# A change to a kernel

A Trainium2 kernel in raw Bass. Each change is traced through the code before it is run; then its result is given, and at the end why.

## The inputs

From the reference program:

~~~python
kernel_name = 'mk_conv_preact_d2_conv_nhwc128_r4_1607e8'
~~~

The reference program's inputs, by name, type and shape:

~~~text
x: float32 [1, 96, 96, 32]
L0_conv_mask: float32 [1, 96, 96]
L0_conv_ln_gamma: float32 [32]
L0_conv_ln_beta: float32 [32]
L0_conv_w_bias: float32 [4, 32]
L0_conv_wq: float32 [4, 32, 32]
L0_conv_wk: float32 [4, 32, 32]
L0_conv_wv: float32 [4, 32, 32]
L0_conv_wg: float32 [4, 32, 32]
L0_conv_bg: float32 [4, 32]
L0_conv_wo: float32 [32, 128]
L0_conv_bo: float32 [32]
L1_conv_mask: float32 [1, 96, 96]
L1_conv_ln_in_w: float32 [32]
L1_conv_ln_in_b: float32 [32]
L1_conv_a_g_w: float32 [32, 32]
L1_conv_a_g_b: float32 [32]
L1_conv_a_p_w: float32 [32, 32]
L1_conv_a_p_b: float32 [32]
L1_conv_b_g_w: float32 [32, 32]
L1_conv_b_g_b: float32 [32]
L1_conv_b_p_w: float32 [32, 32]
L1_conv_b_p_b: float32 [32]
L1_conv_g_w: float32 [32, 32]
L1_conv_g_b: float32 [32]
L1_conv_ln_out_w: float32 [32]
L1_conv_ln_out_b: float32 [32]
L1_conv_z_w: float32 [32, 32]
L1_conv_z_b: float32 [32]
~~~

## The kernel

This version passes the check below. Parts that the changes do not touch are left out, as marked.

~~~python
from contextlib import ExitStack
import concourse.bass as bass
from concourse import mybir
N = 96
C = 32
H = 4
HD = H * C
COPIES = 4
P = 128
TOKENS = N * N
GROUP = 4
BLOCKS = N // GROUP
GN = GROUP * N
CHUNKS = 4
CB = BLOCKS // CHUNKS
BODY = 8
SLOTS = 4
GATES = 3
VALUES = 2
PW = (GATES + VALUES) * C
BANK = 512
QUADS = BLOCKS // 4
FIRST_STACK = 4
STORES = 3
EPS = 1e-5
INF = 1e9
def triangle_kernel(nc, x, mask0, gamma0, beta0, w_bias, wq, wk, wv, wg, bg, wo, bo,
# ... lines 28 to 31 left out
    ALU = mybir.AluOpType
    ACT = mybir.ActivationFunctionType
    AX = mybir.AxisListType
    ctx = ExitStack()
    with ctx:
        def sb(name, shape, dt=f32):
            return ctx.enter_context(nc.sbuf_tensor(name, shape, dt))
        def sem(name):
            return ctx.enter_context(nc.semaphore(name))
        xt = sb("xt", [N, BLOCKS, GROUP, C])
        res = sb("res", [N, BLOCKS, GROUP, C])
        work = sb("work", [N, BLOCKS, GROUP, C])
        square = sb("square", [N, BLOCKS, GROUP, C])
        gate_sb = sb("gate_sb", [N, BLOCKS, GROUP, C])
        x_stack = sb("x_stack", [P, GROUP, BLOCKS, N], f32r)
        ident = sb("ident", [P, P])
        ones = sb("ones", [N, N])
        ident_r = sb("ident_r", [P, N], f32r)
        lo_w = sb("lo_w", [P, 1])
        wq_in = sb("wq_in", [C, H, C])
        wk_in = sb("wk_in", [C, H, C])
        wv_in = sb("wv_in", [HD, C])
        wg_in = sb("wg_in", [HD, C])
        wb_in = sb("wb_in", [H, C])
        wo_in = sb("wo_in", [C, HD])
        tri_in = sb("tri_in", [HD, C])
        tri_in2 = sb("tri_in2", [C, C])
        wz_in = sb("wz_in", [C, C])
        bg_col = sb("bg_col", [HD, 1])
        bg_half = sb("bg_half", [HD, 1])
        bo_row = sb("bo_row", [N, C])
        norm_in = sb("norm_in", [6, C])
        norm_wide = sb("norm_wide", [6, C, GROUP])
        gb = sb("gb", [P, 6])
        rows_in = sb("rows_in", [2, PW + C])
        mask_in = sb("mask_in", [N, N])
        mask1_in = sb("mask1_in", [N, N])
        mask_v = sb("mask_v", [N, N])
        mask_parts = sb("mask_parts", [N, 2, N], f32r)
        mask1_t = sb("mask1_t", [N, N])
        w_hi = sb("w_hi", [P, HD], f32r)
        wa_st = sb("wa_st", [P, HD], f32r)
        wv_st = sb("wv_st", [P, HD], f32r)
        wg_st = sb("wg_st", [P, HD], f32r)
        members = sb("members", [P, GROUP])
        wb_diag = sb("wb_diag", [P, H, GROUP])
        w_wide = sb("w_wide", [P, C, GROUP])
        wo_t = sb("wo_t", [HD, C])
        tri_g = sb("tri_g", [P, GROUP, GATES * C])
        tri_v = sb("tri_v", [P, GROUP, VALUES * C])
# ... lines 82 to 85 left out
        ones_r = sb("ones_r", [P, N], f32r)
        part = sb("part", [N, 2, CHUNKS, C])
        total = sb("total", [N, 2, C])
        chan = sb("chan", [N, 6, C])
        tok = sb("tok", [N, 6, BLOCKS, GROUP])
        u_split = sb("u_split", [P, 2, GN], f32r)
        xs = sb("xs", [P, 2, GROUP, N], f32r)
        u_st = sb("u_st", [P, 2, H, GROUP, N], f32r)
        pair_bias = sb("pair_bias", [N, H, N])
        bias_hi = sb("bias_hi", [P, H, N], f32r)
        bias_lo = sb("bias_lo", [P, 2, GROUP, H, N], f32r)
        neg_max = sb("neg_max", [N, BODY, H])
        den = sb("den", [N, BODY, H])
        rden = sb("rden", [N, BODY, H])
        probs = sb("probs", [N, SLOTS, H, N])
        probs_t = sb("probs_t", [P, 2, H, N])
        v_sb = sb("v_sb", [P, 2, GROUP, HD])
        g_sb = sb("g_sb", [HD, 2, GROUP, N])
        o_sb = sb("o_sb", [HD, 2, GROUP, N])
        gates_ab = sb("gates_ab", [N, 2, GROUP, VALUES * C])
        masked = sb("masked", [N, 2, GROUP, VALUES * C])
        SHARED = max(3 * BLOCKS * N, 2 * C * N + BLOCKS * N)
        shared = sb("shared", [P, SHARED])
        x_t = shared[:, 0:BLOCKS * N].rearrange("p (b j) -> p b j", j=N)
        x_parts = shared[:, BLOCKS * N:3 * BLOCKS * N].rearrange("p (t b j) -> p t b j", t=2, j=N)
        ab = shared[0:N, 0:2 * C * N].rearrange("k (t h i) -> k t h i", t=2, h=C)
        zn_t = shared[:, 2 * C * N:2 * C * N + BLOCKS * N].rearrange("p (b j) -> p b j", j=N)
        tn_t = zn_t
        blocks_t = square[:, :, :, :].rearrange("j b f c -> j (b f c)").rearrange("j (b c f) -> j b c f", c=C, f=GROUP)
        tri_t = xt
        mask_flat = gate_sb[C:C + 2 * GROUP].rearrange("p b f c -> p (b f c)")[:, 0:BLOCKS * N].rearrange(
            "p (b k) -> p b k", k=N)
        bias_t = gate_sb[0:GROUP * H].rearrange("p b f c -> p (b f c)")[:, 0:BLOCKS * N].rearrange(
            "p (b j) -> p b j", j=N)
        banks = [ctx.enter_context(nc.psum_tensor(f"bank{n}", [P, BANK], f32)) for n in range(8)]
        bank_uv = banks[0]
        bank_gy = banks[1]
        bank_t = banks[2]
        bank_o = banks[3]
        bank_s = banks[4:8]
        x_loaded = [sem(f"x_loaded{f}") for f in range(GROUP)]
# ... lines 127 to 142 left out
        mask_split = sem("mask_split")
        mask_spread = sem("mask_spread")
        biased = sem("biased")
# ... lines 146 to 157 left out
        stacked_more = sem("stacked_more")
# ... lines 159 to 165 left out
        u_lo = sem("u_lo")
        staged = [sem(f"staged{n}") for n in range(2)]
        v_done = sem("v_done")
        v_ready = sem("v_ready")
        g_done = sem("g_done")
        g_ready = sem("g_ready")
        scores_done = sem("scores_done")
# ... lines 173 to 181 left out
        y_added = sem("y_added")
# ... lines 183 to 193 left out
        def row(v):
            return v.rearrange("(o c) -> o c", o=1)
        def need(eng, s, value):
            if not isinstance(value, int) or value > 0:
                eng.wait_ge(s, value)
        tri_weights = [a_g_w, b_g_w, g_w, a_p_w]
        tri_biases = [a_g_b, b_g_b, g_b, a_p_b, b_p_b, z_b]
        norm_rows = [gamma0, beta0, ln_in_w, ln_in_b, ln_out_w, ln_out_b]
        S_AHEAD, T_BEHIND, PV_BEHIND = 2, 3, 4
        Y_AFTER = 2 * GROUP + 3
        STEPS = N - GROUP + Y_AFTER + 1
        def live(r, m):
            return 0 <= BODY * r + m < N if isinstance(r, int) else True
        def group(r, m):
            return r * (BODY // GROUP) + m // GROUP
        def par(m):
            return (m // GROUP) % 2
        def uses(r, m):
            return r + m // BODY + 1
        def run_steps(eng, step):
            for m in range(BODY):
                step(0, m)
            with eng.Fori(1, N // BODY - 2) as r:
                for m in range(BODY):
                    step(r, m)
            for s in range(N - 2 * BODY, STEPS):
                step(s // BODY, s % BODY)
        BIAS_AFTER = 3
        STAGED = 7
        ZEROED = 4
        WEIGHT_DMAS = 16 * (9 + len(norm_rows))
        WEIGHT2_DMAS = 16 * (3 + len(tri_weights) + len(tri_biases))
        block = ctx.enter_context(nc.Block())
        @block.sync
        def _(sp):
            for f in range(GROUP):
                sp.dma_start(xt[:, :, f, :],
                             x[0, f * BLOCKS:(f + 1) * BLOCKS].rearrange("b j c -> j b c")).then_inc(x_loaded[f], 16)
            for n, v in enumerate(norm_rows):
                sp.dma_start(norm_in[n:n + 1, :], row(v)).then_inc(weights_loaded, 16)
            sp.dma_start(mask1_in[:, :], mask1[0]).then_inc(weights2_loaded, 16)
            sp.dma_start(tri_in2[:, :], b_p_w).then_inc(weights2_loaded, 16)
            sp.dma_start(wz_in[:, :], z_w).then_inc(weights2_loaded, 16)
            for n, w in enumerate(tri_weights):
                sp.dma_start(tri_in[n * C:(n + 1) * C, :], w).then_inc(weights2_loaded, 16)
            for n, v in enumerate(tri_biases):
                sp.dma_start(rows_in[:, n * C:(n + 1) * C], row(v).to_broadcast([2, C])).then_inc(weights2_loaded, 16)
            for t in range(2):
                sp.wait_ge(mask_split, t + 1)
                sp.dma_start(mask_flat[t * GROUP:(t + 1) * GROUP],
                             mask_parts[:, t, :].bitcast(f32)).then_inc(mask_spread, 16)
            def stack(at, blocks, done):
                for k in range(COPIES):
                    sp.dma_start(x_stack[k * C:(k + 1) * C, :, bass.ds(at, blocks), :].bitcast(f32).rearrange("c f b j -> c f (b j)"),
                                 x_parts[:, k % 2, bass.ds(at, blocks), :].rearrange("p b j -> p (b j)")).then_inc(done, 16)
            sp.wait_ge(parts_ready, FIRST_STACK // 4)
            stack(0, FIRST_STACK, stacked)
            sp.wait_ge(bias_copied, QUADS)
            for h in range(H):
                sp.dma_start(pair_bias[:, h, :], bias_t[h * GROUP:(h + 1) * GROUP]).then_inc(bias_spread, 16)
            sp.wait_ge(zeroed, ZEROED)
            def stage(g, p):
                sp.dma_start(xs[:, p].bitcast(f32),
                             x_stack[:, :, bass.ds(g, 1), :].rearrange("p f b j -> p f (b j)").bitcast(f32)
                             ).then_inc(staged[p], 16)
                for t in range(2):
                    sp.dma_start(bias_lo[N + t:N + t + 1, p].bitcast(f32),
                                 mask_flat[t * GROUP:(t + 1) * GROUP, bass.ds(g, 1), :].to_broadcast([GROUP, H, N])
                                 ).then_inc(staged[p], 16)
                for t, split_done in enumerate((u_hi, u_lo)):
                    sp.wait_ge(split_done, g + 1)
                    for k in (2 * t, 2 * t + 1):
                        sp.dma_start(
                            u_st[k * C:(k + 1) * C, p].bitcast(f32).rearrange("c h f k -> c h (f k)"),
                            u_split[:, t].bitcast(f32)).then_inc(staged[p], 16)
            def step_sp(r, m):
                if m % GROUP or not live(r, m + GROUP):
                    return
                g = group(r, m) + 1
                need(sp, scores_done, GROUP * (g - 1))
                stage(g, par(m + GROUP))
                if m == 0 and live(r, BODY + GROUP * (FIRST_STACK - 2)):
                    need(sp, stacked_more, 16 * COPIES * r)
                    stack(2 * r + FIRST_STACK, 2, stacked_more)
            sp.wait_ge(stacked, 16 * COPIES)
            sp.wait_ge(mask_spread, 32)
            stage(0, 0)
            sp.wait_ge(parts_ready, QUADS)
            run_steps(sp, step_sp)
            for n in range(STORES):
                at = slice(n * BLOCKS // STORES, (n + 1) * BLOCKS // STORES)
                sp.wait_ge(out_ready, (n + 1) * QUADS // STORES)
                for f in range(GROUP):
                    sp.dma_start(out[0, f * BLOCKS:(f + 1) * BLOCKS][at].rearrange("b j c -> j b c"),
                                 square[:, at, f, :]).then_inc(stored, 16)
            sp.wait_ge(stored, 16 * STORES * GROUP)
        @block.gpsimd
        def _(pool):
# ... lines 292 to 304 left out
            for n in range(CHUNKS):
                rows = slice(n * CB, (n + 1) * CB)
                pool.tensor_tensor(res[:, rows], xt[:, rows], bo_row[:, None, None, :].to_broadcast([N, CB, GROUP, C]),
                                   ALU.add).then_inc(biased, 1)
            def normalise(r, m):
                if not live(r, m):
                    return
                pool.wait_ge(rden_ready, BODY * r + m + 1)
                pool.tensor_tensor(probs[:, m % SLOTS], probs[:, m % SLOTS],
                                   rden[:, m, :].unsqueeze(2).to_broadcast([N, H, N]),
                                   ALU.mult).then_inc(probs_ready, 1)
            run_steps(pool, normalise)
        @block.scalar
        def _(act):
# ... lines 319 to 325 left out
            act.dma_start(bg_col[:, :], bg.rearrange("h (d o) -> (h d) o", o=1)).then_inc(weights_loaded, 16)
            act.dma_start(bo_row[:, :], row(bo).to_broadcast([N, C])).then_inc(weights_loaded, 16)
            def squares(k):
                need(act, summed, CHUNKS * k)
                for n in range(CHUNKS):
                    act.wait_ge(centered, CHUNKS * k + n + 1)
                    act.activation(square[:, n * CB:(n + 1) * CB], work[:, n * CB:(n + 1) * CB],
                                   ACT.Square).then_inc(squared, 1)
            def roots(k, t):
                act.wait_ge(var_ready, k + 1)
                act.activation(t[:, 2], t[:, 1], ACT.Sqrt).then_inc(root_ready, 1)
            act.wait_ge(weights_loaded, WEIGHT_DMAS)
            act.activation(wq_in[:, :, :], wq_in[:, :, :], ACT.Copy, scale=float(C) ** -0.5).then_inc(wq_scaled, 1)
            for n in range(3):
                act.wait_ge(prep_mm, n + 1)
                need(act, prep_split, n)
                act.activation(w_hi[:, :], banks[n][:, 0:HD], ACT.Copy).then_inc(prep_hi, 1)
            act.activation(w_wide[0:H], wb_in[:, :].unsqueeze(2).to_broadcast([H, C, GROUP]), ACT.Copy)
            act.activation(norm_wide[:, :, :], norm_in[:, :].unsqueeze(2).to_broadcast([6, C, GROUP]),
# ... lines 345 to 372 left out
            for b in range(QUADS + BIAS_AFTER):
# ... lines 374 to 377 left out
                if b >= BIAS_AFTER:
                    q = b - BIAS_AFTER
                    act.wait_ge(bias_mm, q + 1)
                    act.activation(bias_t[:, 4 * q:4 * q + 4, :].rearrange("p b j -> p (b j)"),
                                   banks[4 + q % 4][0:GROUP * H, 0:GN], ACT.Copy).then_inc(bias_copied, 1)
            def high_part(g, before, times):
                act.wait_ge(u_done, g + 1)
                need(act, staged[before], 16 * STAGED * times)
                act.activation(u_split[:, 0], bank_uv[:, 0:GN], ACT.Copy).then_inc(u_hi, 1)
            def step_act(r, m):
                if not live(r, m):
                    return
                s = BODY * r + m
                act.wait_ge(max_ready, s + 1)
                need(act, t_done, s + 1 - SLOTS)
                for h in range(H):
                    e = act.activation(probs[:, m % SLOTS, h], bank_s[m % 4][0:N, h * N:(h + 1) * N],
                                       ACT.Exp, bias=neg_max[:, m, h:h + 1], accum_out=den[:, m, h:h + 1])
                e.then_inc(exp_done, 1)
                if m % GROUP == 2 and live(r, m + 2 * GROUP):
                    high_part(group(r, m) + 2, par(m + GROUP), uses(r, m + GROUP))
                if m % GROUP == 1:
                    g = group(r, m)
                    act.wait_ge(g_done, g + 1)
                    need(act, o_ready, g - 1)
                    act.activation(g_sb[:, par(m)].rearrange("p i q -> p (i q)"), bank_gy[:, 0:GN], ACT.Tanh,
                                   scale=0.5, bias=bg_half[:, 0:1]).then_inc(g_ready, 1)
            high_part(0, 0, 0)
            act.wait_ge(bias_ready, 1)
            for i in range(GROUP):
                act.activation(bias_lo[0:N, 1, i], bias_lo[0:N, 0, 0].bitcast(f32), ACT.Copy).then_inc(bias_copy, 1)
            high_part(1, 0, 1)
            run_steps(act, step_act)
# ... lines 411 to 413 left out
            roots(3, tok)
            for b in range(BLOCKS):
                act.wait_ge(proj_done, 2 * b + 1)
                need(act, ab_ready, b - 1)
                gates = banks[b % 2][0:N, 0:GATES * HD].rearrange("p (f c) -> p f c", f=GROUP)
                act.activation(gates_ab[:, b % 2], gates[:, :, 0:2 * C], ACT.Sigmoid).then_inc(gates_ready, 1)
                act.activation(gate_sb[:, b], gates[:, :, 2 * C:3 * C], ACT.Sigmoid).then_inc(gates_ready, 1)
            for b in range(C // GROUP):
                act.wait_ge(tri_done, b + 1)
# ... lines 423 to 428 left out
        def _(dve):
            chain = [0]
            def link(ins):
                chain[0] += 1
                ins.then_inc(dve_chain, 1)
                dve.wait_ge(dve_chain, chain[0])
            def split(dst, hi, src, lows):
                return dve.scalar_tensor_tensor(dst, hi.bitcast(f32), lows, src, ALU.mult, ALU.add)
# ... lines 437 to 444 left out
            dve.tensor_reduce(members[:, :], ident[:, :].rearrange("p (c f) -> p f c", f=GROUP), AX.X,
                              ALU.add).then_inc(consts_made, 1)
            dve.tensor_scalar(lo_row[:, :], ident[0:2, 1:2], -1.0, None, ALU.mult)
            link(dve.memset(ident_r[N:P, :].bitcast(f32), 0.0))
            dve.memset(ident_r[N:N + 2, :].bitcast(f32), 1.0).then_inc(consts_made, 1)
            def root_of(t, q, k, scale):
                dve.tensor_scalar(t[:, 1], q, scale, EPS, ALU.mult, ALU.add).then_inc(var_ready, 1)
                dve.wait_ge(root_ready, k + 1)
                link(dve.reciprocal(t[:, 3], t[:, 2]))
            def chunk(n):
                return slice(n * CB, (n + 1) * CB)
            def weight_stacks():
                for n, dst in enumerate((wa_st, wv_st, wg_st)):
                    dve.wait_ge(prep_hi, n + 1)
                    to = dst[:, :] if n else dst[:, :].rearrange("p (c h) -> p h c", h=H)
                    at = (lambda v: v) if n else (lambda v: v.rearrange("p (h c) -> p h c", h=H))
                    split(to, at(w_hi[:, :]), at(banks[n][:, 0:HD]), lo_w[:, 0:1]).then_inc(prep_split, 1)
                link(dve.tensor_scalar(mask_v[:, :], mask_in[:, :], -1.0, INF, ALU.add, ALU.mult))
                dve.tensor_copy(mask_parts[:, 0], mask_v[:, :]).then_inc(mask_split, 1)
                dve.wait_ge(mask_split, 1)
                dve.tensor_tensor(mask_parts[:, 1], mask_v[:, :], mask_parts[:, 0].bitcast(f32),
                                  ALU.subtract).then_inc(mask_split, 1)
            def group_norm(src, layer):
                k = 2 * layer
                for n in range(CHUNKS):
                    if layer:
                        at = src[:, chunk(n)].rearrange("p b f c -> p c (b f)")
                    else:
                        dve.wait_ge(x_loaded[n], 16)
                        at = src[:, :, n, :].rearrange("p b c -> p c b")
                    ins = dve.tensor_reduce(part[:, 0, n, :], at, AX.X, ALU.add)
                link(ins)
                dve.tensor_reduce(total[:, 0, :], part[:, 0].rearrange("p n c -> p c n"), AX.X,
                                  ALU.add).then_inc(chan_total, 1)
                if not layer:
                    weight_stacks()
                dve.wait_ge(chan_mm, k + 1)
                link(dve.tensor_scalar(chan[:, 0], bank_s[2][0:N, 0:C], 1.0 / TOKENS, None, ALU.mult))
                for n in range(CHUNKS):
                    dve.tensor_tensor(work[:, chunk(n)], src[:, chunk(n)], over_rows(chan[:, 0, :]),
                                      ALU.subtract).then_inc(centered, 1)
                for n in range(CHUNKS):
                    dve.wait_ge(squared, CHUNKS * k + n + 1)
                    dve.tensor_reduce(part[:, 1, n, :], square[:, chunk(n)].rearrange("p b f c -> p c (b f)"),
                                      AX.X, ALU.add).then_inc(summed, 1)
                dve.wait_ge(summed, CHUNKS * (k + 1))
                dve.tensor_reduce(total[:, 1, :], part[:, 1].rearrange("p n c -> p c n"), AX.X,
                                  ALU.add).then_inc(chan_total, 1)
                dve.wait_ge(chan_mm, k + 2)
                root_of(chan, bank_s[3][0:N, 0:C], k, 1.0 / TOKENS)
                for n in range(CHUNKS):
                    link(dve.tensor_tensor(work[:, chunk(n)], work[:, chunk(n)], over_rows(chan[:, 3, :]), ALU.mult))
            def over_rows(v):
                return v[:, None, None, :].to_broadcast([N, CB, GROUP, C])
            def over_channels(v):
                return v.unsqueeze(3).to_broadcast([N, CB, GROUP, C])
            def layer_norm(src, k):
# ... lines 502 to 506 left out
                for n in range(CHUNKS):
                    dve.wait_ge(squared, CHUNKS * k + n + 1)
                    dve.tensor_reduce(tok[:, 5, chunk(n)], square[:, chunk(n)], AX.X, ALU.add).then_inc(summed, 1)
                dve.wait_ge(summed, CHUNKS * (k + 1))
                root_of(tok, tok[:, 5], k, 1.0 / C)
                for n in range(CHUNKS):
# ... lines 513 to 525 left out
            def low_part(g):
                dve.wait_ge(u_hi, g + 1)
                dve.tensor_tensor(u_split[:, 1], bank_uv[:, 0:GN], u_split[:, 0].bitcast(f32),
                                  ALU.subtract).then_inc(u_lo, 1)
            low_part(0)
            dve.wait_ge(bias_spread, 16 * H)
            dve.wait_ge(zeroed, ZEROED)
            link(dve.tensor_copy(bias_hi[0:N], pair_bias[:, :, :]))
            for i in range(GROUP):
                dve.tensor_tensor(bias_lo[0:N, 0, i], pair_bias[:, :, :], bias_hi[0:N].bitcast(f32),
                                  ALU.subtract).then_inc(bias_ready, 1)
            def minus_max(r, m):
                dve.wait_ge(scores_done, BODY * r + m + 1)
                dve.tensor_reduce(neg_max[:, m % BODY, :],
                                  bank_s[m % 4][0:N, 0:H * N].rearrange("p (h k) -> p h k", h=H),
                                  AX.X, ALU.max, negate=True).then_inc(max_ready, 1)
            def step_dve(r, m):
                s = BODY * r + m
                n = m % GROUP
                if n == 0 and live(r, m - 2 * GROUP):
                    g, p = group(r, m - 2 * GROUP), par(m)
                    dve.wait_ge(pv_done, GROUP * g + GROUP)
                    dve.wait_ge(g_ready, g + 1)
                    dve.scalar_tensor_tensor(o_sb[:, p].rearrange("p i q -> p (i q)"),
                                             g_sb[:, p].rearrange("p i q -> p (i q)"), 1.0, bank_o[:, 0:GN],
                                             ALU.add, ALU.mult).then_inc(o_ready, 1)
                if live(r, m + 1):
                    minus_max(r, m + 1)
                if n == 3 and live(r, m + 2 * GROUP):
                    low_part(group(r, m) + 2)
                if n == 1 and live(r, m):
                    g = group(r, m)
                    dve.wait_ge(v_done, g + 1)
                    need(dve, pv_done, GROUP * g - GROUP)
                    dve.tensor_copy(v_sb[0:N, par(m)].rearrange("p i c -> p (i c)"),
                                    bank_uv[0:N, :]).then_inc(v_ready, 1)
                if live(r, m - T_BEHIND):
                    dve.wait_ge(t_done, s - T_BEHIND + 1)
                    need(dve, pv_done, s - T_BEHIND - 1)
                    dve.tensor_copy(probs_t[0:N, (m - T_BEHIND) % 2].rearrange("p h q -> p (h q)"),
                                    bank_t[0:N, 0:H * N]).then_inc(t_ready, 1)
                if live(r, m - 1):
                    dve.wait_ge(exp_done, s)
                    at = (m - 1) % BODY
                    dve.reciprocal(rden[:, at, :], den[:, at, :]).then_inc(rden_ready, 1)
                if n == 3 and live(r, m - Y_AFTER):
                    g = group(r, m - Y_AFTER)
                    dve.wait_ge(y_done, g + 1)
                    dve.wait_ge(biased, CHUNKS)
                    rows = res[:, bass.ds(g, 1)].rearrange("p b f c -> p (b f c)")
                    dve.tensor_tensor(rows, bank_gy[0:N, GN:BANK], rows, ALU.add).then_inc(y_added, 1)
            low_part(1)
            minus_max(0, 0)
            run_steps(dve, step_dve)
            dve.wait_ge(y_added, BLOCKS)
            group_norm(res, 1)
            layer_norm(work, 3)
            for b in range(QUADS):
                dve.wait_ge(block_t, b + 1)
                dve.tensor_scalar(zn_t[:, 4 * b:4 * b + 4, :].rearrange("p b j -> p (b j)"), banks[b % 4][:, 0:GN],
                                  gb[:, 2:3], gb[:, 3:4], ALU.mult, ALU.add).then_inc(zn_ready, 1)
            dve.wait_ge(prep2_copied, 1)
            for b in range(BLOCKS):
                dve.wait_ge(gates_ready, 2 * b + 1)
                link(dve.tensor_tensor(
# ... lines 591 to 600 left out
            for b in range(QUADS):
                dve.wait_ge(block_t, QUADS + b + 1)
                dve.tensor_scalar(tn_t[:, 4 * b:4 * b + 4, :].rearrange("p b j -> p (b j)"), banks[b % 4][:, 0:GN],
                                  gb[:, 4:5], gb[:, 5:6], ALU.mult, ALU.add).then_inc(tn_ready, 1)
            for b in range(QUADS):
                at = slice(4 * b, 4 * b + 4)
                dve.wait_ge(z_done, b + 1)
                link(dve.tensor_tensor(square[:, at], banks[4 + b % 4][0:N, :].rearrange("p (b f c) -> p b f c", f=GROUP, c=C),
                                       gate_sb[:, at], ALU.mult))
                dve.tensor_tensor(square[:, at], square[:, at], res[:, at], ALU.add).then_inc(out_ready, 1)
        @block.tensor
        def _(pe):
            pe.wait_ge(ident_made, 1)
            def fourfold(bank, at, w, moving):
                for k in range(COPIES):
                    mm = pe.matmul(bank[k * C:(k + 1) * C, at], w, moving, start=True, stop=True)
                return mm
            def wide(w):
                return w.rearrange("p c f -> p (c f)")
            def channel_sums(layer, t):
                pe.wait_ge(chan_total, 2 * layer + t + 1)
                pe.matmul(bank_s[t + 2][0:N, 0:C], ones[:, :], total[:, t, :], start=True, stop=True).then_inc(chan_mm, 1)
            pe.wait_ge(consts_made, 3)
            channel_sums(0, 0)
            pe.wait_ge(weights_loaded, WEIGHT_DMAS)
            pe.wait_ge(wq_scaled, 1)
            for h in range(H):
                mm = fourfold(banks[0], slice(h * C, (h + 1) * C), wk_in[:, h, :], wq_in[:, h, :])
            mm.then_inc(prep_mm, 1)
            fourfold(banks[1], slice(0, HD), wv_in[:, :], ident[:, :]).then_inc(prep_mm, 1)
            fourfold(banks[2], slice(0, HD), wg_in[:, :], ident[:, :]).then_inc(prep_mm, 1)
            pe.wait_ge(widened, 1)
            pe.transpose(banks[3][:, 0:H], wide(w_wide[0:H]), ident[0:H, 0:H])
# ... lines 634 to 636 left out
            def block_transposes(b, done, after, ready):
                pe.wait_ge(normed, CHUNKS * done + (4 * b + 3) // CB + 1)
                need(pe, ready, b - 3)
                for n in range(4):
                    mm = pe.transpose(banks[b % 4][:, n * N:(n + 1) * N],
                                      blocks_t[:, 4 * b + n].rearrange("p c f -> p (c f)"), ident[0:N, 0:N])
                mm.then_inc(after, 1)
            pe.wait_ge(weights2_loaded, WEIGHT2_DMAS)
            pe.wait_ge(prep_split, 3)
            pe.wait_ge(prep_copied, 1)
            for n, (bank, rows) in enumerate(((banks[3], HD), (banks[4], C), (banks[5], C))):
                pe.wait_ge(widened, n + 2)
                pe.transpose(bank[:, 0:rows], wide(w_wide[0:rows]), ident[0:rows, 0:rows]).then_inc(prep2_mm, 1)
            pe.transpose(banks[2][0:N, 0:N], mask1_in[:, :], ident[0:N, 0:N]).then_inc(prep2_mm, 1)
            pe.wait_ge(prep2_copied, 1)
            for b in range(QUADS + BIAS_AFTER - 1):
                if b < QUADS:
                    block_transposes(b, 0, transposed, x_t_ready)
                q = b - BIAS_AFTER + 1
                if q >= 0:
                    pe.wait_ge(x_t_ready, q + 1)
                    need(pe, bias_copied, q - 3)
                    pe.matmul(banks[4 + q % 4][0:GROUP * H, 0:GN], wb_diag[:, :, :].rearrange("p h f -> p (h f)"),
                              x_t[:, 4 * q:4 * q + 4, :].rearrange("p b j -> p (b j)"),
                              start=True, stop=True).then_inc(bias_mm, 1)
            def u_projection(g):
                need(pe, u_lo, g)
                need(pe, v_ready, g - 1)
                pe.matmul(bank_uv[:, 0:GN], wa_st[:, :], x_stack[:, :, bass.ds(g, 1), :].rearrange("p f b j -> p f (b j)"),
                          start=True, stop=True).then_inc(u_done, 1)
            def scores_of(r, m):
                g, p, i = group(r, m), par(m), m % GROUP
                if i == 0:
                    pe.wait_ge(staged[p], 16 * STAGED * uses(r, m))
                need(pe, exp_done, BODY * r + m - 3)
                scores = bank_s[m % 4][0:N, 0:H * N]
                pe.matmul(scores, xs[:, p, i, :], u_st[:, p, :, i, :], start=True, stop=False)
                pe.matmul(scores, ident_r[:, :], bias_hi[:, :, :].rearrange("p h k -> p (h k)"),
                          start=False, stop=False)
                pe.matmul(scores, ident_r[:, :], bias_lo[:, p, i].rearrange("p h k -> p (h k)"),
                          start=False, stop=True).then_inc(scores_done, 1)
            def step_pe(r, m):
                s = BODY * r + m
                n = m % GROUP
                if live(r, m + S_AHEAD):
                    scores_of(r, m + S_AHEAD)
                if live(r, m) and n == 0:
                    g, p = group(r, m), par(m)
                    need(pe, g_ready, g)
                    if live(r, m + 3 - GROUP - Y_AFTER):
                        pe.wait_ge(y_added, group(r, m + 3 - GROUP - Y_AFTER) + 1)
                    pe.matmul(bank_gy[:, 0:GN], wg_st[:, :], xs[:, p].rearrange("p i q -> p (i q)"),
                              start=True, stop=True).then_inc(g_done, 1)
                    pe.wait_ge(u_lo, min(g + 2, BLOCKS) if isinstance(r, int) else g + 2)
                    for i in range(GROUP):
                        mm = pe.matmul(bank_uv[0:N, i * HD:(i + 1) * HD], xs[:, p, i, :], wv_st[:, :],
                                       start=True, stop=True)
                    mm.then_inc(v_done, 1)
                if live(r, m - T_BEHIND):
                    pe.wait_ge(probs_ready, s - T_BEHIND + 1)
                    need(pe, t_ready, s - T_BEHIND)
                    for h in range(H):
                        mm = pe.transpose(bank_t[0:N, h * N:(h + 1) * N], probs[:, (m - T_BEHIND) % SLOTS, h, :],
                                          ident[0:N, 0:N])
                    mm.then_inc(t_done, 1)
                if n == 2 and live(r, m + 2 * GROUP):
                    need(pe, stacked_more, 16 * COPIES * r)
                    u_projection(group(r, m) + 2)
                if n == 3 and live(r, m - Y_AFTER):
                    g, p = group(r, m - Y_AFTER), par(m - Y_AFTER)
                    pe.wait_ge(o_ready, g + 1)
                    pe.wait_ge(g_ready, min(group(r, m) + 1, BLOCKS) if isinstance(r, int) else group(r, m) + 1)
                    for i in range(GROUP):
                        mm = pe.matmul(bank_gy[0:N, GN + i * C:GN + (i + 1) * C], o_sb[:, p, i, :], wo_t[:, :],
                                       start=True, stop=True)
                    mm.then_inc(y_done, 1)
                if live(r, m - PV_BEHIND):
                    j = m - PV_BEHIND
                    g, p, i = group(r, j), par(j), j % GROUP
                    pe.wait_ge(t_ready, s - PV_BEHIND + 1)
                    if i == 0:
                        pe.wait_ge(v_ready, g + 1)
                        need(pe, o_ready, g)
                    for h in range(H):
                        mm = pe.matmul(bank_o[h * C:(h + 1) * C, i * N:(i + 1) * N],
                                       v_sb[:, p, i, h * C:(h + 1) * C], probs_t[:, j % 2, h, :],
                                       start=True, stop=True)
                    mm.then_inc(pv_done, 1)
            pe.wait_ge(stacked, 16 * COPIES)
            u_projection(0)
            pe.wait_ge(zeroed, ZEROED)
            pe.wait_ge(bias_ready, GROUP)
            pe.wait_ge(bias_copy, GROUP)
            u_projection(1)
            for m in range(S_AHEAD):
                scores_of(0, m)
# ... lines 733 to 735 left out
            for b in range(QUADS):
                block_transposes(b, 1, block_t, zn_ready)
            pe.wait_ge(zn_ready, QUADS)
            pe.wait_ge(rows_split, 1)
            for b in range(BLOCKS):
                need(pe, gates_ready, 2 * b - 2)
                need(pe, ab_ready, b - 1)
                for bank, w, at, width in ((banks[b % 2], tri_g, 0, GATES * C),
# ... lines 744 to 747 left out
                    pe.matmul(to, zn_t[:, b, :], w[:, :, :].rearrange("p f c -> p (f c)"),
                              start=False, stop=True).then_inc(proj_done, 1)
            pe.wait_ge(ab_ready, BLOCKS)
            for b in range(C // GROUP):
                need(pe, tri_copied, b - 3)
                for n in range(GROUP):
                    h = b * GROUP + n
                    mm = pe.matmul(banks[4 + b % 4][0:N, n * N:(n + 1) * N], ab[:, 1, h, :], ab[:, 0, h, :],
                                   start=True, stop=True)
                mm.then_inc(tri_done, 1)
            for b in range(QUADS):
                block_transposes(b, 2, block_t, tn_ready)
            for b in range(QUADS):
                pe.wait_ge(tn_ready, b + 1)
                need(pe, out_ready, b - 3)
                for n in range(4):
# ... lines 764 to 766 left out
                    mm = pe.matmul(at, tn_t[:, 4 * b + n, :], tri_z[:, :, :].rearrange("p f c -> p (f c)"),
                                   start=False, stop=True)
                mm.then_inc(z_done, 1)
_INS = ["x", "L0_conv_mask", "L0_conv_ln_gamma", "L0_conv_ln_beta", "L0_conv_w_bias", "L0_conv_wq",
        "L0_conv_wk", "L0_conv_wv", "L0_conv_wg", "L0_conv_bg", "L0_conv_wo", "L0_conv_bo", "L1_conv_mask",
# ... lines 772 to 774 left out
def kernel(**inputs):
# ... lines 776 to 781 left out
    for name in _INS:
        a = _np.ascontiguousarray(inputs[name])
        arrays[f"in_{name}"] = a
        args.append(nc.dram_tensor(f"in_{name}", a.shape, _mybir.dt.from_np(a.dtype), kind="ExternalInput").ap())
    args.append(nc.dram_tensor("out_y", inputs["x"].shape, _mybir.dt.float32, kind="ExternalOutput").ap())
# ... lines 787 to 790 left out
~~~

## The check

Each version is built for the chip and then run in the instruction-level simulator with its race detector on. The run must end, and the outputs must be finite and agree with the reference within bounds. A version can fail by a data race, a semaphore race, a deadlock, NaN or inf, wrong values, a read of memory that it has not written, or a refusal by the build. The simulator fills memory that was never written with NaN and refuses most reads of bytes that still belong to an earlier tile.

## Change 1, to the kernel above

~~~diff
--- before.py
+++ after.py
@@ -38,10 +38,11 @@
             return ctx.enter_context(nc.sbuf_tensor(name, shape, dt))
         def sem(name):
             return ctx.enter_context(nc.semaphore(name))
-        xt = sb("xt", [N, BLOCKS, GROUP, C])
+        maps = sb("maps", [N, 3, BLOCKS, GROUP, C])
+        xt = maps[:, 0]
         res = sb("res", [N, BLOCKS, GROUP, C])
-        work = sb("work", [N, BLOCKS, GROUP, C])
-        square = sb("square", [N, BLOCKS, GROUP, C])
+        work = maps[:, 1]
+        square = maps[:, 2]
         gate_sb = sb("gate_sb", [N, BLOCKS, GROUP, C])
         x_stack = sb("x_stack", [P, GROUP, BLOCKS, N], f32r)
         ident = sb("ident", [P, P])
@@ -67,7 +68,7 @@
         mask_in = sb("mask_in", [N, N])
         mask1_in = sb("mask1_in", [N, N])
         mask_v = sb("mask_v", [N, N])
-        mask_parts = sb("mask_parts", [N, 2, N], f32r)
+        mask_parts = sb("mask_parts", [N, 2, H, N])
         mask1_t = sb("mask1_t", [N, N])
         w_hi = sb("w_hi", [P, HD], f32r)
         wa_st = sb("wa_st", [P, HD], f32r)
@@ -111,10 +112,10 @@
         ab = shared[0:N, 0:2 * C * N].rearrange("k (t h i) -> k t h i", t=2, h=C)
         zn_t = shared[:, 2 * C * N:2 * C * N + BLOCKS * N].rearrange("p (b j) -> p b j", j=N)
         tn_t = zn_t
-        blocks_t = square[:, :, :, :].rearrange("j b f c -> j (b f c)").rearrange("j (b c f) -> j b c f", c=C, f=GROUP)
+        blocks_t = square.rearrange("j b f c -> j (b f c)").rearrange("j (b c f) -> j b c f", c=C, f=GROUP)
         tri_t = xt
-        mask_flat = gate_sb[C:C + 2 * GROUP].rearrange("p b f c -> p (b f c)")[:, 0:BLOCKS * N].rearrange(
-            "p (b k) -> p b k", k=N)
+        mask_flat = maps[0:2 * GROUP].rearrange("p t b f c -> p (t b f c)").rearrange(
+            "p (b n) -> p b n", b=BLOCKS)
         bias_t = gate_sb[0:GROUP * H].rearrange("p b f c -> p (b f c)")[:, 0:BLOCKS * N].rearrange(
             "p (b j) -> p b j", j=N)
         banks = [ctx.enter_context(nc.psum_tensor(f"bank{n}", [P, BANK], f32)) for n in range(8)]
@@ -200,8 +201,8 @@
         tri_biases = [a_g_b, b_g_b, g_b, a_p_b, b_p_b, z_b]
         norm_rows = [gamma0, beta0, ln_in_w, ln_in_b, ln_out_w, ln_out_b]
         S_AHEAD, T_BEHIND, PV_BEHIND = 2, 3, 4
-        Y_AFTER = 2 * GROUP + 3
-        STEPS = N - GROUP + Y_AFTER + 1
+        Y_AFTER = 2 * GROUP + 1
+        STEPS = N - GROUP + Y_AFTER + 2
         def live(r, m):
             return 0 <= BODY * r + m < N if isinstance(r, int) else True
         def group(r, m):
@@ -219,7 +220,7 @@
             for s in range(N - 2 * BODY, STEPS):
                 step(s // BODY, s % BODY)
         BIAS_AFTER = 3
-        STAGED = 7
+        STAGED = 6
         ZEROED = 4
         WEIGHT_DMAS = 16 * (9 + len(norm_rows))
         WEIGHT2_DMAS = 16 * (3 + len(tri_weights) + len(tri_biases))
@@ -238,16 +239,17 @@
                 sp.dma_start(tri_in[n * C:(n + 1) * C, :], w).then_inc(weights2_loaded, 16)
             for n, v in enumerate(tri_biases):
                 sp.dma_start(rows_in[:, n * C:(n + 1) * C], row(v).to_broadcast([2, C])).then_inc(weights2_loaded, 16)
-            for t in range(2):
-                sp.wait_ge(mask_split, t + 1)
-                sp.dma_start(mask_flat[t * GROUP:(t + 1) * GROUP],
-                             mask_parts[:, t, :].bitcast(f32)).then_inc(mask_spread, 16)
             def stack(at, blocks, done):
                 for k in range(COPIES):
                     sp.dma_start(x_stack[k * C:(k + 1) * C, :, bass.ds(at, blocks), :].bitcast(f32).rearrange("c f b j -> c f (b j)"),
                                  x_parts[:, k % 2, bass.ds(at, blocks), :].rearrange("p b j -> p (b j)")).then_inc(done, 16)
             sp.wait_ge(parts_ready, FIRST_STACK // 4)
             stack(0, FIRST_STACK, stacked)
+            sp.wait_ge(mask_split, 2)
+            sp.wait_ge(transposed, QUADS)
+            for t in range(2):
+                sp.dma_start(mask_flat[t * GROUP:(t + 1) * GROUP],
+                             mask_parts[:, t].rearrange("i h k -> i (h k)")).then_inc(mask_spread, 16)
             sp.wait_ge(bias_copied, QUADS)
             for h in range(H):
                 sp.dma_start(pair_bias[:, h, :], bias_t[h * GROUP:(h + 1) * GROUP]).then_inc(bias_spread, 16)
@@ -256,10 +258,8 @@
                 sp.dma_start(xs[:, p].bitcast(f32),
                              x_stack[:, :, bass.ds(g, 1), :].rearrange("p f b j -> p f (b j)").bitcast(f32)
                              ).then_inc(staged[p], 16)
-                for t in range(2):
-                    sp.dma_start(bias_lo[N + t:N + t + 1, p].bitcast(f32),
-                                 mask_flat[t * GROUP:(t + 1) * GROUP, bass.ds(g, 1), :].to_broadcast([GROUP, H, N])
-                                 ).then_inc(staged[p], 16)
+                sp.dma_start(bias_lo[N:N + 2, p].bitcast(f32).rearrange("t f h k -> t f (h k)"),
+                             mask_flat[:, bass.ds(g, 1), :]).then_inc(staged[p], 16)
                 for t, split_done in enumerate((u_hi, u_lo)):
                     sp.wait_ge(split_done, g + 1)
                     for k in (2 * t, 2 * t + 1):
@@ -394,9 +394,9 @@
                     e = act.activation(probs[:, m % SLOTS, h], bank_s[m % 4][0:N, h * N:(h + 1) * N],
                                        ACT.Exp, bias=neg_max[:, m, h:h + 1], accum_out=den[:, m, h:h + 1])
                 e.then_inc(exp_done, 1)
-                if m % GROUP == 2 and live(r, m + 2 * GROUP):
+                if m % GROUP == 0 and live(r, m + 2 * GROUP):
                     high_part(group(r, m) + 2, par(m + GROUP), uses(r, m + GROUP))
-                if m % GROUP == 1:
+                if m % GROUP == 3:
                     g = group(r, m)
                     act.wait_ge(g_done, g + 1)
                     need(act, o_ready, g - 1)
@@ -460,9 +460,10 @@
                     at = (lambda v: v) if n else (lambda v: v.rearrange("p (h c) -> p h c", h=H))
                     split(to, at(w_hi[:, :]), at(banks[n][:, 0:HD]), lo_w[:, 0:1]).then_inc(prep_split, 1)
                 link(dve.tensor_scalar(mask_v[:, :], mask_in[:, :], -1.0, INF, ALU.add, ALU.mult))
-                dve.tensor_copy(mask_parts[:, 0], mask_v[:, :]).then_inc(mask_split, 1)
+                over_heads = mask_v[:, None, :].to_broadcast([N, H, N])
+                dve.tensor_copy(mask_parts[:, 0].bitcast(f32r), over_heads).then_inc(mask_split, 1)
                 dve.wait_ge(mask_split, 1)
-                dve.tensor_tensor(mask_parts[:, 1], mask_v[:, :], mask_parts[:, 0].bitcast(f32),
+                dve.tensor_tensor(mask_parts[:, 1].bitcast(f32r), over_heads, mask_parts[:, 0],
                                   ALU.subtract).then_inc(mask_split, 1)
             def group_norm(src, layer):
                 k = 2 * layer
@@ -551,9 +552,9 @@
                                              ALU.add, ALU.mult).then_inc(o_ready, 1)
                 if live(r, m + 1):
                     minus_max(r, m + 1)
-                if n == 3 and live(r, m + 2 * GROUP):
+                if n == 1 and live(r, m + 2 * GROUP):
                     low_part(group(r, m) + 2)
-                if n == 1 and live(r, m):
+                if n == 3 and live(r, m):
                     g = group(r, m)
                     dve.wait_ge(v_done, g + 1)
                     need(dve, pv_done, GROUP * g - GROUP)
@@ -568,8 +569,8 @@
                     dve.wait_ge(exp_done, s)
                     at = (m - 1) % BODY
                     dve.reciprocal(rden[:, at, :], den[:, at, :]).then_inc(rden_ready, 1)
-                if n == 3 and live(r, m - Y_AFTER):
-                    g = group(r, m - Y_AFTER)
+                if n == 2 and live(r, m - 1 - Y_AFTER):
+                    g = group(r, m - 1 - Y_AFTER)
                     dve.wait_ge(y_done, g + 1)
                     dve.wait_ge(biased, CHUNKS)
                     rows = res[:, bass.ds(g, 1)].rearrange("p b f c -> p (b f c)")
@@ -680,18 +681,9 @@
                 n = m % GROUP
                 if live(r, m + S_AHEAD):
                     scores_of(r, m + S_AHEAD)
-                if live(r, m) and n == 0:
-                    g, p = group(r, m), par(m)
-                    need(pe, g_ready, g)
-                    if live(r, m + 3 - GROUP - Y_AFTER):
-                        pe.wait_ge(y_added, group(r, m + 3 - GROUP - Y_AFTER) + 1)
-                    pe.matmul(bank_gy[:, 0:GN], wg_st[:, :], xs[:, p].rearrange("p i q -> p (i q)"),
-                              start=True, stop=True).then_inc(g_done, 1)
-                    pe.wait_ge(u_lo, min(g + 2, BLOCKS) if isinstance(r, int) else g + 2)
-                    for i in range(GROUP):
-                        mm = pe.matmul(bank_uv[0:N, i * HD:(i + 1) * HD], xs[:, p, i, :], wv_st[:, :],
-                                       start=True, stop=True)
-                    mm.then_inc(v_done, 1)
+                if n == 0 and live(r, m + 2 * GROUP):
+                    need(pe, stacked_more, 16 * COPIES * r)
+                    u_projection(group(r, m) + 2)
                 if live(r, m - T_BEHIND):
                     pe.wait_ge(probs_ready, s - T_BEHIND + 1)
                     need(pe, t_ready, s - T_BEHIND)
@@ -699,17 +691,26 @@
                         mm = pe.transpose(bank_t[0:N, h * N:(h + 1) * N], probs[:, (m - T_BEHIND) % SLOTS, h, :],
                                           ident[0:N, 0:N])
                     mm.then_inc(t_done, 1)
-                if n == 2 and live(r, m + 2 * GROUP):
-                    need(pe, stacked_more, 16 * COPIES * r)
-                    u_projection(group(r, m) + 2)
-                if n == 3 and live(r, m - Y_AFTER):
+                if n == 1 and live(r, m - Y_AFTER):
                     g, p = group(r, m - Y_AFTER), par(m - Y_AFTER)
                     pe.wait_ge(o_ready, g + 1)
-                    pe.wait_ge(g_ready, min(group(r, m) + 1, BLOCKS) if isinstance(r, int) else group(r, m) + 1)
+                    pe.wait_ge(g_ready, min(g + 2, BLOCKS) if isinstance(r, int) else g + 2)
                     for i in range(GROUP):
                         mm = pe.matmul(bank_gy[0:N, GN + i * C:GN + (i + 1) * C], o_sb[:, p, i, :], wo_t[:, :],
                                        start=True, stop=True)
                     mm.then_inc(y_done, 1)
+                if live(r, m) and n == 2:
+                    g, p = group(r, m), par(m)
+                    need(pe, g_ready, g)
+                    if live(r, m - 1 - Y_AFTER):
+                        pe.wait_ge(y_added, group(r, m - 1 - Y_AFTER) + 1)
+                    pe.matmul(bank_gy[:, 0:GN], wg_st[:, :], xs[:, p].rearrange("p i q -> p (i q)"),
+                              start=True, stop=True).then_inc(g_done, 1)
+                    pe.wait_ge(u_lo, min(g + 3, BLOCKS) if isinstance(r, int) else g + 3)
+                    for i in range(GROUP):
+                        mm = pe.matmul(bank_uv[0:N, i * HD:(i + 1) * HD], xs[:, p, i, :], wv_st[:, :],
+                                       start=True, stop=True)
+                    mm.then_inc(v_done, 1)
                 if live(r, m - PV_BEHIND):
                     j = m - PV_BEHIND
                     g, p, i = group(r, j), par(j), j % GROUP
~~~

### Trace

**Step 1, the hunks in order.**
- `xt`, `work`, `square` become slices 0, 1, 2 of one tensor `maps`.
- `mask_parts` grows from [N, 2, N] f32r to [N, 2, H, N] f32.
- `mask_flat` moves from `gate_sb` partitions 32 to 39 to `maps` partitions 0 to 7, all three slices.
- `Y_AFTER` goes 11 to 9, and `STEPS` becomes N - GROUP + 11.
- `STAGED` goes 7 to 6.
- On SP the mask DMAs move after the first `stack` and wait on `mask_split` 2 and `transposed` QUADS. Two mask DMAs per stage become one.
- ACT: `high_part` moves from n=2 to n=0, the Tanh from n=1 to n=3.
- DVE: the mask split writes four head copies, `low_part` moves from n=3 to n=1, the `v_sb` copy from n=1 to n=3, the y add to n=2.
- PE: `u_projection` moves from n=2 to n=0, the y matmuls from n=3 to n=1, the gate and v matmuls from n=0 to n=2.

**Step 2, shapes of the mask path.** A `maps` partition has 3\*24\*4\*32 = 9216 elements. Split with b=24 that gives n=384, which is H\*N. `mask_parts[:, t]` flattens to [96, 384] and goes to [4, 24, 384], so row i lands at partition i // 24 and block i % 24. That matches i = f\*24 + b. The staged DMA reads [8, 1, 384] and writes [2, 4, 384], 3072 elements each. Partition 4t + f maps to t, f in order. No element is named twice in the destination. The shapes agree in count and order.

**Step 3, the staging count.** `stage` now increments `staged[p]` for `xs` once, for `bias_lo` once, and for `u_st` four times: 6\*16 = 96. `STAGED = 6` agrees, for ACT and for PE.

**Step 4, the mask split operands.** DVE writes `mask_parts[:, 0]` through an f32r bitcast of a tensor of the same width. The subtract reads it plainly after `dve.wait_ge(mask_split, 1)`, and both inputs start at partition 0. `mask_v` was completed by `link`. The growth is 2304 bytes per partition; part of the allocations is left out, so no total can be formed.

**Step 5, who still needs `maps` when the mask lands?** The mask DMAs wait for `transposed` QUADS. By then PE has read `square` through `blocks_t`, and `work` has been consumed to make `square`. Later writers of `work` come after `dve.wait_ge(y_added, BLOCKS)`, by which time every stage has been consumed.

`xt` has another reader: the pool's `pool.tensor_tensor(res[:, rows], xt[:, rows], ...)`, which increments `biased`. SP has no printed wait on `biased`; the only printed one is `dve.wait_ge(biased, CHUNKS)` in the y add. Partitions 0 to 7 of `xt` may therefore be overwritten while Pool reads them. Lines before Pool's loop and parts of `layer_norm` are left out, so an order through them cannot be excluded. This race stays possible.

**Step 6, the y pipeline.** For group 0, PE pv finishes at step 7, DVE makes `o_ready` 1 at step 8, PE issues y at step 9, and DVE adds at step 10. PE at step 10 runs the gate matmul of group 2 behind `y_added` 1. DVE's earlier waits in step 10 need scores issued at PE step 9 and the transpose issued earlier in PE step 10. The last y is step 101 and the last add step 102; `STEPS` = 103 covers both. In a middle trip r=5, m=1: s=41, group 10 + (-8 // 4) = 8, which is 32 // 4. The y indices hold.

**Step 7, does `bank_uv` rotation still close?** The bank carries u of group g+2 and v of group g in turn. The helper is unchanged: `need(pe, u_lo, g)` and `need(pe, v_ready, g - 1)`. Formerly v(g) was issued at n=0, copied by DVE at n=1, and u(g+2) was issued at n=2 behind `v_ready` g+1. Now the PE order in a group is u(g+2) at n=0, then v(g) at n=2.

Run by hand:
- Before the loop, `u_projection(0)` and `u_projection(1)` need `v_ready` -1 and 0, so neither waits. `scores_of(0, 0)` and `scores_of(0, 1)` are issued.
- PE step 0: `scores_of(0, 2)`, then n=0 and live(0, 8). `need(pe, stacked_more, 0)` is no wait. `u_projection(2)` needs `u_lo` 2, which DVE delivers by `low_part(1)`.
- It then needs `v_ready` 1.

**Step 8, who can raise `v_ready` to 1?** Only DVE's `tensor_copy(v_sb...)` `.then_inc(v_ready, 1)`, at n=3, behind `dve.wait_ge(v_done, g + 1)`, that is `v_done` 1. `v_done` comes only from PE's `mm.then_inc(v_done, 1)` at n=2 of step 2, later on the same PE stream than the blocked wait. Nothing printed increments `v_ready` or `v_done` earlier; an initial extra count would also break the passing meaning `v_ready` = groups copied.

**Step 9, do the others free it?** ACT at step 0 computes its exponentials, then `high_part(2, ...)` waits for `u_done` 3, which the blocked projection would give. DVE at step 1 reaches `low_part(2)` and waits `u_hi` 3 from ACT. DVE never reaches step 3. Pool and SP end up waiting for these engines. The cycle is closed: PE waits on DVE's copy, and that copy waits on a PE matmul behind the wait.

**Step 10, is it timing dependent?** No. The wait value 1 and the position of the v matmuls are fixed in program order. The new line `pe.wait_ge(u_lo, ... g + 3)` before v shows that u(g+2) is meant to come first, while the helper's `g - 1` still asks for v(g). A middle trip would have the same gap: at group 10, u(12) asks for `v_ready` 11, with v(10) still ahead.

**Step 11, weighing.** Two faults stand out. The missing order between the mask DMA and Pool's read of `xt` comes earlier in the program, but is only possible, since deciding lines are left out. The `v_ready` wait in `u_projection(2)` is certain on every schedule: PE stops in step 0 of the main loop, and ACT, DVE, Pool and SP stop behind it. The forecast is a deadlock, with a race on `xt` as the chief alternative.

Verdict before the run: it deadlocks (chance of passing: 2 in 100).

### Result

The version failed with a data race.

~~~text
RaceCondition: Single-core race (core 0)
WRITE(maps) without proper synchronization with prior op READ(maps) which is Pool instruction #12, but this WRITE is only synchronized with Pool instructions through #7. The current op is SDMA packets on HWDGE queue of SP (qSPDynamicHW) engines 0,1,2,3 (#27 on engine 0).
Prior Instruction I-292 :  PL TensorTensor wait:S[x_loaded3]>=16 out=[dt.float32@res_set:[[3072, 96], [1, 768]]] in=[dt.float32@maps_set:[[9216, 96], [1, 768]], dt.float32@bo_row_set:[[32, 96], [0, 6], [0, 4], [1, 32]]] op=AluOpType.add  update:S[biased]++1
Current Instruction I-82 :  SP DMACopy wait:S[transposed]>=6 out=[dt.float32@maps_set:[[9216, 4], [384, 24], [1, 384]]] in=[dt.float32@mask_parts_set:[[768, 96], [1, 1], [1, 384]]] queue=qSPDynamicHW mode=Copy oob_is_err=True cce_op=AluOpType.bypass single_packet=False ant_dge_precooked=False  update:S[mask_spread]+=16
~~~

## Trying a fix

Step 5: the reported SP DMA writes `maps` unordered after I-292, Pool #12, ordered only through #7; `biased` 4 closes it. Steps 7 to 9: `u_projection` needs `g - 2`. Same slip in `stage`: scores 4(g-1) precede the moved readers of `xs`, so `v_done` g-1 replaces `scores_done`.

~~~diff
--- before.py
+++ after.py
@@ -248,4 +248,5 @@
             sp.wait_ge(mask_split, 2)
             sp.wait_ge(transposed, QUADS)
+            sp.wait_ge(biased, CHUNKS)
             for t in range(2):
                 sp.dma_start(mask_flat[t * GROUP:(t + 1) * GROUP],
@@ -271,5 +272,5 @@
                     return
                 g = group(r, m) + 1
-                need(sp, scores_done, GROUP * (g - 1))
+                need(sp, v_done, g - 1)
                 stage(g, par(m + GROUP))
                 if m == 0 and live(r, BODY + GROUP * (FIRST_STACK - 2)):
@@ -663,5 +664,5 @@
             def u_projection(g):
                 need(pe, u_lo, g)
-                need(pe, v_ready, g - 1)
+                need(pe, v_ready, g - 2)
                 pe.matmul(bank_uv[:, 0:GN], wa_st[:, :], x_stack[:, :, bass.ds(g, 1), :].rearrange("p f b j -> p f (b j)"),
                           start=True, stop=True).then_inc(u_done, 1)
~~~

All four Pool reads precede the mask writes. Before u(g), `v_ready` g-2 covers v(g-3), the preceding tenant of `bank_uv`. Staging g waits for v(g-2), issued after that group's scores and gate matmul; v(g-2) needs only u(g) split, and that split needs staging g-1, so no cycle appears. The new waits add no storage. Left-out accesses to `maps` remain the chief risk, but passing is likely. Chance of passing: 86 in 100.

The patched version passed the check.

The pass confirms that the three hunks together meet the check; the patched version was not run on a chip. No run tested a hunk alone, so the `v_ready` and `xs` faults rest on the code.

The patch cures the reported race. It takes away the overlap of the mask DMAs with Pool's adds, and of restaging a slot with the gate and v matmuls that still read that slot of `xs`.

"needs only u(g) split" is too narrow: `g_ready` and `y_added` waits also precede v.

## Why change 1 failed

A write needs an order behind an earlier read of the same bytes by another engine; the rule comes from the message. Before the change `xt` was its own tensor and `mask_flat` lay in `gate_sb`, so no such order was needed.

The Trainium skill's architecture overview calls unsynchronised access to the same memory a real hazard. On a chip a late Pool add could put mask values into `res`. Whether timing would hide it is not run.

The trace in hindsight. Step 5 found the exact pair, then left it as "This race stays possible". Step 11 ranked it under the deadlock, although the mask DMAs precede the main loop. The printed code spoke strongly for it: after the `biased` adds Pool's printed code has only `normalise`, which belongs to that loop, and the one printed wait on `biased` stands in `step_dve`, later than the mask DMAs. The checker tracks synchronisation, so it needs no unlucky timing.

Steps 7 to 10 hold by the code: `need(pe, v_ready, g - 1)` asks for 1 at g=2, before the first v matmul. The failing run stopped earlier, so the hang is not run. In the patched version `g - 2` is 0 there.

No step visited the reuse of `xs`. `need(sp, scores_done, GROUP * (g - 1))` admits `stage(2, 0)` at 4, reached by scores issued at PE step 1, while the gate and v matmuls of group 0 now read `xs` at step 2. The patched version asks for `v_done` 1 there.

To carry over. When a buffer is laid over another tensor's bytes, list every engine that still reads or writes the old tensor and find, for each, an order from its last access there to the new write, for example by a wait of the new writer or through a chain of other waits. A missing one before the main loop is met before a hang inside it.
